# A change to a kernel

A Trainium2 kernel in raw Bass for eight cores. Each change is traced through the code before it is run; then its result is given, and at the end why.

## The inputs

From the reference program:

~~~python
kernel_name = 'mk_macaron_d1_jaxref_1024_02a5f0'
def setup_inputs(seed: int = 0):
    np.random.seed(seed)
    _w = jnp.asarray
    def _L0_attn_setup():
        import jax, jax.numpy as jnp
        import numpy as np
        D_MODEL = 1024
        N_HEADS = 16
        HEAD_DIM = D_MODEL // N_HEADS
        key = jax.random.key(seed)
        ks = jax.random.split(key, 9)
        B, T = (2, 2048)
        s = 1.0 / np.sqrt(D_MODEL)
        x = jax.random.normal(ks[0], (B, T, D_MODEL), dtype=jnp.float32)
        Wq = jax.random.uniform(ks[1], (D_MODEL, D_MODEL), jnp.float32, -s, s)
        bq = jax.random.uniform(ks[2], (D_MODEL,), jnp.float32, -s, s)
        Wk = jax.random.uniform(ks[3], (D_MODEL, D_MODEL), jnp.float32, -s, s)
        bk = jax.random.uniform(ks[4], (D_MODEL,), jnp.float32, -s, s)
        Wv = jax.random.uniform(ks[5], (D_MODEL, D_MODEL), jnp.float32, -s, s)
        bv = jax.random.uniform(ks[6], (D_MODEL,), jnp.float32, -s, s)
        Wp = jax.random.uniform(ks[7], (D_MODEL, D_MODEL), jnp.float32, -s, s)
        bp = jax.random.uniform(ks[8], (D_MODEL,), jnp.float32, -s, s)
        return {'x': x, 'Wq': Wq, 'bq': bq, 'Wk': Wk, 'bk': bk, 'Wv': Wv, 'bv': bv, 'Wp': Wp, 'bp': bp}
    _L0_attn_in = _L0_attn_setup()
    def _L0_ffn_setup():
        import jax, jax.numpy as jnp
        import numpy as np
        E = 8
        K = 2
        D = 1024
        B, N = (4, 4096)
        DC = 512
        key = jax.random.key(seed)
        ks = jax.random.split(key, 6)
        x = jax.random.normal(ks[0], (B, N, D), jnp.float32)
        cond = jax.random.normal(ks[1], (B, N, DC), jnp.float32)
        mask = jnp.ones((B, N), jnp.float32)
        W_shared = jax.random.normal(ks[2], (D, D), jnp.float32) * 0.02
        W_expert = jax.random.normal(ks[3], (D, D), jnp.float32) * 0.02
        W_gate = jax.random.normal(ks[4], (D, E - 1), jnp.float32) * 0.02
        bias = jnp.zeros((D,), jnp.float32)
        return dict(x=x, cond=cond, mask=mask, W_shared=W_shared, W_expert=W_expert, W_gate=W_gate, bias=bias)
    _L0_ffn_in = _L0_ffn_setup()
    _d = {
        "L0_attn_x": _L0_attn_in["x"],
        "L0_attn_Wq": _L0_attn_in["Wq"],
        "L0_attn_bq": _L0_attn_in["bq"],
        "L0_attn_Wk": _L0_attn_in["Wk"],
        "L0_attn_bk": _L0_attn_in["bk"],
        "L0_attn_Wv": _L0_attn_in["Wv"],
        "L0_attn_bv": _L0_attn_in["bv"],
        "L0_attn_Wp": _L0_attn_in["Wp"],
        "L0_attn_bp": _L0_attn_in["bp"],
        "L0_ffn_cond": _L0_ffn_in["cond"],
        "L0_ffn_mask": _L0_ffn_in["mask"],
        "L0_ffn_W_shared": _L0_ffn_in["W_shared"],
        "L0_ffn_W_expert": _L0_ffn_in["W_expert"],
        "L0_ffn_W_gate": _L0_ffn_in["W_gate"],
        "L0_ffn_bias": _L0_ffn_in["bias"],
    }
    _x0 = _d["L0_attn_x"]
    _d["L0_attn_x"] = jax.random.normal(jax.random.fold_in(jax.random.key(seed), 1), (16, 2048, 1024), dtype=_x0.dtype)
    del _x0
    return _d
~~~

## The kernel

This version passes the check below. Parts that the changes do not touch are left out, as marked.

~~~python
import contextlib
import numpy as np
import concourse.bass as bass
import concourse.mybir as mybir
from concourse.bass_utils import run_bass_kernel_spmd
F32 = mybir.dt.float32
BF16 = mybir.dt.bfloat16
AF = mybir.ActivationFunctionType
ALU = mybir.AluOpType
AX = mybir.AxisListType
D = 1024
SEQ = 2048
NSEQ = 2
NCHUNK = 8
NTILE = 32
DCN = 8
HPN = 8
EPS = 1e-5
SCALE = 0.125
BOUND = -0.55 * SCALE
NXA = 6
NXC = 8
NXN = 4
NQK = 4
NST = 6
QUADS_HP = 20
NQUAD = NSEQ * HPN * QUADS_HP
def quad(k):
    hpg, r = divmod(k, QUADS_HP)
    s, hp = divmod(hpg, HPN)
    c = 0
    while r >= 2 * (c + 1):
        r -= 2 * (c + 1)
        c += 1
    return s, hp, c, 2 * r, hpg * 4 + c
def is_first(k):
    return quad(k)[3] == 0
def is_end(k):
    s, hp, c, j, u = quad(k)
    return j == 4 * c + 2
def is_diag(k):
    s, hp, c, j, u = quad(k)
    return j >= 4 * c
def k_off(c, j):
    return max(0, j - 4 * c) * 128
def ffn_order(l, i):
    out = []
    for t in range(4):
        for h in range(2):
            out.append(("f", l, 4 * i + t, h))
        if t:
            out.append(("sx", l, 4 * i + t - 1))
    out.append(("sx", l, 4 * i + 3))
    return out
def qkv_order(i):
    return ([("q", i, hp) for hp in range(HPN)] + [("k", i, hp) for hp in range(HPN)]
            + [("v", 4 * i + t, h) for t in range(4) for h in range(2)])
def a_order():
    parts = [[], []]
    o = parts[0]
# ... lines 61 to 84 left out
    for i in range(1, 9):
        if i == 5:
            o = parts[1]
        x = qkv_order(i - 1)
        aux = {k: [] for k in range(24)}
        if i < 8:
            aux[1].append(("r", 1, i))
            for t in range(4):
                aux[2 + t].append(("a", 1, 4 * i + t))
                aux[6 + t].append(("t", 1, 4 * i + t))
        if i < 7:
            for t in range(4):
                aux[4 + t].append(("ld", 4 * i + 4 + t))
                aux[8 + t].append(("st", 4 * i + 4 + t))
                aux[13 + t].append(("a", 0, 4 * i + 4 + t))
                aux[16 + t].append(("t", 0, 4 * i + 4 + t))
            aux[12].append(("r", 0, i + 1))
            aux[20].append(("ga", 0, i + 1))
            aux[22].append(("gb", 0, i + 1))
        for k, e in enumerate(x):
# ... lines 105 to 109 left out
            if k == 9:
                o.append(("n", 0, i - 1))
            if k == 17:
                o.append(("n", 1, i - 1))
        if i in (4, 8):
            o += [("b1", i // 4 - 1), ("b2", i // 4 - 1)]
        if i < 7:
            o += ffn_order(0, i + 1)
    return parts
def c_order():
    parts = [[], []]
    for i in range(9):
        o = parts[0] if i < 4 else parts[1]
        if i < 8:
            if i in (0, 4):
                o += [("ol", i)] + [("xl", 4 * i + t) for t in range(4)]
            for t in range(4):
                for h in range(2):
                    o.append(("p", 4 * i + t, h))
                    if i and t + h == 1:
                        o.append(("gb" if t else "ga", 1, i - 1))
            if i not in (3, 7):
                o += [("ol", i + 1)]
        rest = [("r", 2, i)] + [("a", 2, 4 * i + t) for t in range(4)] if i < 8 else []
        trs = [("t", 2, 4 * i + t) for t in range(4)] if i < 8 else []
        if i == 8:
            o += [("ga", 1, 7), ("gb", 1, 7)]
        if i:
            for e in ffn_order(1, i - 1):
                o.append(e)
                if e[0] == "f" and rest:
                    o.append(rest.pop(0))
        o += rest + trs
        if i < 7 and i + 1 != 4:
            o += [("xl", 4 * i + 4 + t) for t in range(4)]
    return parts
HEAVY = ("q", "k", "v", "f", "p")
def merge(quads, other, lead, tail):
    out = []
    weight = sum(e[0] in HEAVY for e in other)
    n, done, pos = len(quads) - tail, 0, 0
    while pos < len(other) and done < lead:
        done += other[pos][0] in HEAVY
        out.append(other[pos])
        pos += 1
    base = done
    for m, k in enumerate(quads):
        out.append(("qd", k))
        if k and is_end(k - 1):
            out.append(("oe", quad(k - 1)[4]))
        if k >= 3 and is_end(k - 3):
            out.append(("os", quad(k - 3)[4]))
        if k % QUADS_HP == 1 and (k // QUADS_HP + 1) % HPN:
            out.append(("al", k // QUADS_HP + 1))
        want = min(weight, base + (weight - base) * (m + 1) / n)
        while pos < len(other) and (done < want or other[pos][0] not in HEAVY):
            if other[pos][0] in HEAVY and done + 0.5 > want:
                break
            done += other[pos][0] in HEAVY
            out.append(other[pos])
            pos += 1
        if is_diag(k):
            out.append(("mk", k))
        if k and is_end(k - 1):
            out.append(("bc", quad(k - 1)[4]))
        if pos == len(other) and k // QUADS_HP == HPN - 1 and ("al", HPN) not in out:
            out.append(("al", HPN))
    assert pos == len(other)
    return out
def make_order():
    a0, a1 = a_order()
    c0, c1 = c_order()
    half = NQUAD // 2
    o = a0 + [("al", 0)]
    o += merge(range(half), a1, 6, 12)
    o += merge(range(half, NQUAD), c0, 0, 2)
    last = quad(NQUAD - 1)[4]
    o += [("qd", NQUAD), ("oe", last), ("bc", last), ("os", last)]
    return o + c1
ORDER = make_order()
SHARED = {}
# ... lines 191 to 194 left out
XNUSE = {}
# ... lines 196 to 198 left out
XNENTRY = {v: k for k, v in XNUSE.items()}
def qk_n(i, hp, is_k):
    return 16 * i + 8 * is_k + hp
def build_program():
    nc = bass.Bass("TRN2", target_bir_lowering=False)
    x_in = nc.dram_tensor("x", [NSEQ * SEQ, D], F32, kind="ExternalInput").ap()
    out = nc.dram_tensor("out", [NSEQ * SEQ, D], F32, kind="ExternalOutput").ap()
    wts = nc.dram_tensor("wts", [D, D], F32, kind="ExternalInput").ap()
    wte = nc.dram_tensor("wte", [D, D], F32, kind="ExternalInput").ap()
    wtq = nc.dram_tensor("wtq", [D, D], F32, kind="ExternalInput").ap()
    wtk = nc.dram_tensor("wtk", [D, D], F32, kind="ExternalInput").ap()
    wtv = nc.dram_tensor("wtv", [D, D], F32, kind="ExternalInput").ap()
    wtp = nc.dram_tensor("wtp", [D, D], F32, kind="ExternalInput").ap()
    wg = nc.dram_tensor("wg", [D, 7], F32, kind="ExternalInput").ap()
    b_q = nc.dram_tensor("b_q", [1, D], F32, kind="ExternalInput").ap()
    b_k = nc.dram_tensor("b_k", [1, D], F32, kind="ExternalInput").ap()
    b_v = nc.dram_tensor("b_v", [1, D], F32, kind="ExternalInput").ap()
    b_p = nc.dram_tensor("b_p", [1, D], F32, kind="ExternalInput").ap()
    b_f = nc.dram_tensor("b_f", [1, D], F32, kind="ExternalInput").ap()
    x1d = nc.dram_tensor("x1d", [NTILE, 128, D], F32, kind="Internal").ap()
    qd = nc.dram_tensor("qd", [NSEQ, HPN, 128, SEQ], BF16, kind="Internal").ap()
    kd = nc.dram_tensor("kd", [NSEQ, HPN, 128, SEQ], BF16, kind="Internal").ap()
    vd = nc.dram_tensor("vd", [NSEQ, 16, 128, D], BF16, kind="Internal").ap()
    od = nc.dram_tensor("od", [NSEQ, 4, HPN, 128, 512], BF16, kind="Internal").ap()
    with contextlib.ExitStack() as st:
        def sb(name, shape, dt):
            return st.enter_context(nc.sbuf_tensor(name, shape, dt))
        def sem(name):
            return st.enter_context(nc.semaphore(name))
        WF = sb("WF", [128, DCN, D], BF16)
        WP = sb("WP", [128, DCN, D], BF16)
        WQKV = sb("WQKV", [128, 3, DCN, D], BF16)
        WGT = sb("WGT", [128, DCN, 7], BF16)
        WGS = sb("WGS", [128, DCN, 7], F32)
        BQ = sb("BQ", [128, DCN], F32)
        BK = sb("BK", [128, DCN], F32)
        BV = sb("BV", [128, D], BF16)
        BP = sb("BP", [128, D], BF16)
        BF = sb("BF", [128, D], BF16)
        TRI = sb("TRI", [128, 128], BF16)
        IDE = sb("IDE", [128, 128], BF16)
        ONES = sb("ONES", [128, 128], BF16)
        SEL = sb("SEL", [128, 2, 128], BF16)
        BD = sb("BD", [128, 2, 32], BF16)
        ATT = sb("ATT", [128, 2, 3 * SEQ], BF16)
        PT = sb("PT", [128, 2, 4, 512], BF16)
        OS = sb("OS", [128, 2, 512], F32)
        DSB = sb("DSB", [128, 2, 512], BF16)
        LNR = sb("LNR", [128, 512], F32)
        RR = sb("RR", [128, 2, 512], F32)
        OTT = sb("OTT", [128, 2, 512], BF16)
        XC = sb("XC", [128, NXA, D], F32)
        XN = sb("XN", [128, NXN, D], BF16)
        XT1 = sb("XT1", [128, DCN, 512], BF16)
        XT2 = sb("XT2", [128, 2, DCN, 512], BF16)
        QKS = sb("QKS", [128, NQK, 512], BF16)
        SQ = sb("SQ", [128, 8, 512], BF16)
        VST = sb("VST", [128, 2, D], BF16)
        BNS = sb("BNS", [128, 2, 12], F32)
        MV = sb("MV", [128, 3, 2, 4, 2], F32)
        LV = sb("LV", [128, 3, 4], F32)
        RS = sb("RS", [128, 3, 2, 4], F32)
        GM = sb("GM", [128, 4], F32)
        GD = sb("GD", [128, 4, 8], F32)
        GE = sb("GE", [128, 4, 8], F32)
        G8 = sb("G8", [128, 4, 8], F32)
        GT = sb("GT", [128, 4], F32)
        GR = sb("GR", [128, 4], F32)
        GW = sb("GW", [128, 4, 2], F32)
        GG = sb("GG", [128, 4], F32)
        NQN = sb("NQN", [128, 2, 4], F32)
        NM = sb("NM", [128, 2], F32)
        NV = sb("NV", [128, 1], F32)
        DG = sb("DG", [128, 128], BF16)
        MB = sb("MB", [128, NSEQ, 4, 2], F32)
        PS = st.enter_context(nc.psum_tensor("PS", [128, 8, 512], F32))
        S_BANK, O_BANK, D_BANK, SH_BANK = 0, 4, 5, 6
        OTC = WQKV[:, 0, :, :].rearrange("p c (b f) -> p b c f", b=2)
        XCC = WQKV[:, 1:3, :, :].bitcast(F32).rearrange("p a c f -> p (a c) f").rearrange(
            "p (n m) f -> p n (m f)", n=NXC)
        STG = ATT[:, :, :].bitcast(F32).rearrange("p a f -> p (a f)").rearrange("p (n f) -> p n f", n=NST)
        BST = XT2[:, :, :, :].bitcast(F32).rearrange("p a c f -> p (a c f)").rearrange("p (n f) -> p n f", n=4)
        def xtile(l, n):
            return XC[:, n % NXA, :] if l < 2 else XCC[:, n % NXC, :]
        def sbank(e):
            return PS[:, SH_BANK + SHARED[e][0], :]
# ... lines 285 to 293 left out
        d_v = [sem("d_v%d" % i) for i in range(2)]
        d_al = [sem("d_al%d" % i) for i in range(2)]
        d_os = [sem("d_os%d" % i) for i in range(2)]
        d_ol = [sem("d_ol%d" % i) for i in range(2)]
# ... lines 298 to 300 left out
        p_pv = sem("p_values")
# ... lines 302 to 305 left out
        v_mk = sem("v_mask")
# ... lines 307 to 312 left out
        a_ex = sem("a_exp")
# ... lines 314 to 317 left out
        def filled(e, entry):
            b, m = SHARED[entry]
            e.wait_ge(p_sh[b], m + 1)
        def read_out(e, entry):
            b, m = SHARED[entry]
            e.wait_ge(r_sh[b], m + 1)
        def was_filled(instr, entry):
            instr.then_inc(p_sh[SHARED[entry][0]], 1)
        def was_read(instr, entry):
            instr.then_inc(r_sh[SHARED[entry][0]], 1)
        def diag_units(k):
            full, r = divmod(k, QUADS_HP)
            n = 16 * full
            for kk in range(k - r, k):
                n += 2 * is_diag(kk)
            return n
        def gpsimd_program(e):
            n = 0
            def const(instr):
                nonlocal n
                instr.then_inc(g_c, 1)
                n += 1
                e.wait_ge(g_c, n)
            const(e.memset(TRI[:, :], 0.0))
            const(e.affine_select(out=TRI[:, :], in_=TRI[:, :], compare_op=ALU.is_gt,
                                  fill=1.0, base=0, pattern=[[-1, 128]], channel_multiplier=1))
            const(e.memset(IDE[:, :], 0.0))
            const(e.affine_select(out=IDE[:, :], in_=IDE[:, :], compare_op=ALU.not_equal,
                                  fill=1.0, base=0, pattern=[[-1, 128]], channel_multiplier=1))
            const(e.memset(ONES[:, :], 1.0))
            const(e.memset(SEL[:, :, :], 0.0))
            const(e.memset(SEL[0:64, 0, 0:64], 1.0 / 32))
            const(e.memset(SEL[64:128, 0, 64:128], 1.0 / 32))
            const(e.memset(SEL[0:32, 1, 0:64], 1.0 / 32))
            const(e.memset(SEL[64:96, 1, 64:128], 1.0 / 32))
            const(e.memset(BD[:, :, :], 0.0))
            for b in range(2):
                const(e.memset(BD[0:64, b, 2 * b:2 * b + 1], 1.0))
                const(e.memset(BD[64:128, b, 2 * b + 1:2 * b + 2], 1.0))
            const(e.memset(GE[:, :, :], 0.0))
            assert n == G_CONST
            done = 0
            for en in ORDER:
                if en[0] == "a" and en[1] != 1:
                    l, m = en[1], en[2]
                    e.wait_ge(v_c, V_CONST)
                    e.wait_ge(v_a[l], m + 1)
                    x = xtile(l, m)
                    e.tensor_tensor(x, x, BF[:, :], ALU.add).then_inc(g_b[l], 1)
                elif en[0] == "xl":
                    m = en[1]
                    e.wait_ge(d_xc[m % NXC], 16 * (m // NXC + 1))
                    x = xtile(2, m)
                    e.tensor_tensor(x, x, BP[:, :], ALU.add).then_inc(g_b[1], 1)
                elif en[0] in ("q", "k"):
                    m = qk_n(en[1], en[2], en[0] == "k")
                    read_out(e, en)
                    if m >= 8:
                        filled(e, ("n", (m // 8 - 1) % 2, (m // 8 - 1) // 2))
                    q = QKS[:, m % NQK, :]
                    e.tensor_tensor(SQ[:, m % 8, :], q, q, ALU.mult).then_inc(g_sq, 1)
                elif en[0] == "bc":
                    u = en[1]
                    e.wait_ge(a_rc, u + 1)
                    e.wait_ge(v_oe, u + 1)
                    if u >= 2:
                        e.wait_ge(d_os[u % 2], 16 * (u // 2))
                    e.tensor_tensor(OTT[:, u % 2, :], OS[:, u % 2, :], RR[:, u % 2, :],
                                    ALU.mult).then_inc(g_ot, 1)
        G_CONST = 16
        V_CONST = 3
        def sync_program(e):
# ... lines 390 to 396 left out
            for en in ORDER:
# ... lines 398 to 433 left out
                elif en[0] == "v" and en[2] == 1:
# ... lines 435 to 437 left out
                    e.dma_start(out=vd[m // 16, m % 16], in_=VST[:, m % 2, :]).then_inc(d_v[m % 2], 16)
                elif en[0] == "al":
                    hpg = en[1]
                    s, hp = divmod(hpg, HPN)
                    if hp == 0:
                        last = qk_n(4 * s + 3, HPN - 1, 1)
                        for b in range(NQK):
                            e.wait_ge(d_qk[b], 16 * ((last - b) // NQK + 1))
                        for b in range(2):
                            e.wait_ge(d_v[b], 16 * 8 * (s + 1))
                    if hpg == 0:
                        e.wait_ge(a_wc, 32)
                    if hpg >= 2:
                        e.wait_ge(p_pv, QUADS_HP * (hpg - 1))
                    a = ATT[:, hpg % 2, :]
                    e.dma_start(out=a[:, 0:SEQ], in_=qd[s, hp]).then_inc(d_al[hpg % 2], 16)
                    e.dma_start(out=a[:, SEQ:2 * SEQ], in_=kd[s, hp]).then_inc(d_al[hpg % 2], 16)
                    e.dma_start(out=a[:, 2 * SEQ:3 * SEQ].rearrange("p (j f) -> p j f", j=16),
                                in_=vd[s, :, :, hp * 128:(hp + 1) * 128].rearrange(
                                    "j p f -> p j f")).then_inc(d_al[hpg % 2], 16)
                elif en[0] == "os":
                    u = en[1]
                    hpg, c = divmod(u, 4)
                    s, hp = divmod(hpg, HPN)
                    e.wait_ge(g_ot, u + 1)
                    e.dma_start(out=od[s, c, hp], in_=OTT[:, u % 2, :]).then_inc(d_os[u % 2], 16)
                elif en[0] == "ol":
                    i = en[1]
                    s, c = divmod(i, 4)
                    u = (s * HPN + HPN - 1) * 4 + c
# ... lines 468 to 472 left out
                    e.dma_start(out=OTC[:, i % 2, :, :],
                                in_=od[s, c].rearrange("h p f -> p h f")).then_inc(d_ol[i % 2], 16)
# ... lines 475 to 483 left out
        def tensor_program(e):
            e.wait_ge(g_c, G_CONST)
            e.wait_ge(v_c, V_CONST)
            def bank_free(en):
                b, m = SHARED[en]
                if m:
                    e.wait_ge(r_sh[b], m)
            def scores(k):
                s, hp, c, j, u = quad(k)
                a = ATT[:, (s * HPN + hp) % 2, :]
                if k % QUADS_HP == 0:
                    hpg = s * HPN + hp
                    e.wait_ge(d_al[hpg % 2], 48 * (hpg // 2 + 1))
                for m in range(2):
                    off = k_off(c, j + m)
                    if k:
                        e.wait_ge(a_ex, 2 * (k - 1) + m + 1)
                    for h in range(2):
                        i = e.matmul(PS[:, S_BANK + 2 * m + h, off:512],
                                     a[64 * h:64 * h + 64, SEQ + (j + m) * 128:SEQ + (j + m + 1) * 128],
                                     a[64 * h:64 * h + 64, c * 512 + off:(c + 1) * 512],
                                     start=True, stop=True)
                    i.then_inc(p_qk, 1)
            def values(k):
                s, hp, c, j, u = quad(k)
                end = 4 * c + 3
                a = ATT[:, (s * HPN + hp) % 2, :]
                e.wait_ge(a_ex, 2 * k + 2)
                if is_diag(k):
                    e.wait_ge(v_mk, diag_units(k) + 2)
                if j == 0 and u:
                    e.wait_ge(v_oe, u)
                for m in range(2):
                    off = k_off(c, j + m)
                    v = 2 * SEQ + (j + m) * 128
                    for h in range(2):
                        e.matmul(PS[64 * h:64 * h + 64, O_BANK, off:512],
                                 a[:, v + 64 * h:v + 64 * h + 64], PT[:, k % 2, 2 * m + h, off:512],
                                 start=(j + m == 0), stop=(j + m == end))
                for m in range(2):
                    off = k_off(c, j + m)
                    for h in range(2):
                        g = 2 * h + (m if c else 0)
                        i = e.matmul(PS[32 * g:32 * g + 32, D_BANK, off:512], ONES[:, 0:32],
                                     PT[:, k % 2, 2 * m + h, off:512],
                                     start=(j == 0 and (m == 0 or c > 0)),
                                     stop=(j + m >= end - (1 if c else 0)))
                i.then_inc(p_pv, 1)
            for en in ORDER:
                kind = en[0]
                if kind == "qd":
# ... lines 535 to 537 left out
                    if k:
                        values(k - 1)
# ... lines 540 to 608 left out
                elif kind == "bc":
# ... lines 610 to 612 left out
                    was_filled(e.matmul(sbank(en), SEL[:, 0 if u % 4 else 1, :], DSB[:, u % 2, :],
# ... lines 614 to 626 left out
        def vector_program(e):
            nch = 0
            def step(instr):
                nonlocal nch
                instr.then_inc(v_ch, 1)
                nch += 1
                e.wait_ge(v_ch, nch)
            def stats(l, n):
                i, t = divmod(n, 4)
                x = xtile(l, n)
                e.bn_stats(BNS[:, n % 2, 0:6], x[:, 0:512])
                step(e.bn_stats(BNS[:, n % 2, 6:12], x[:, 512:1024]))
                e.bn_aggr(MV[:, l, i % 2, t, :], BNS[:, n % 2, :]).then_inc(v_s[l], 1)
# ... lines 640 to 645 left out
            for en in ORDER:
# ... lines 647 to 728 left out
                elif kind == "n":
                    w, i = en[1], en[2]
                    filled(e, en)
                    was_read(e.reduce_max(NQN[:, w, i % 4:i % 4 + 1], sbank(en), axis=AX.X), en)
                elif kind == "b1":
                    read_out(e, ("n", 1, 4 * en[1] + 3))
                    step(e.tensor_reduce(NM[:, :], NQN[:, :, :], axis=AX.X, op=ALU.max))
                    step(e.tensor_scalar(NV[:, :], NM[:, 0:1], NM[:, 1:2], BOUND, ALU.add, ALU.mult))
                    e.tensor_scalar(DG[:, :], IDE[:, :], NV[:, 0:1], None, ALU.mult).then_inc(v_dg, 1)
                elif kind == "b2":
                    s = en[1]
                    filled(e, en)
                    i = e.tensor_reduce(MB[:, s, :, :],
# ... lines 742 to 744 left out
                elif kind == "mk":
                    k = en[1]
                    s, hp, c, j, u = quad(k)
                    for m in range(2):
                        off = k_off(c, j + m)
                        e.wait_ge(a_ex, 2 * k + m + 1)
                        p = PT[:, k % 2, 2 * m:2 * m + 2, off:off + 128]
                        e.tensor_tensor(p, p, TRI[:, :].unsqueeze(1).broadcast_to([128, 2, 128]),
                                        ALU.mult).then_inc(v_mk, 1)
                elif kind == "oe":
                    u = en[1]
                    k = (u // 4) * QUADS_HP + (2, 6, 12, 20)[u % 4]
                    e.wait_ge(p_pv, k)
# ... lines 758 to 771 left out
        def scalar_program(e):
            nch = 0
            for en in ORDER:
# ... lines 775 to 792 left out
                elif kind == "qd" and en[1] < NQUAD:
                    k = en[1]
                    s, hp, c, j, u = quad(k)
                    if k == 0 or k == NQUAD // 2:
                        read_out(e, ("b2", s))
                    for m in range(2):
                        off = k_off(c, j + m)
                        e.wait_ge(p_qk, 2 * k + m + 1)
                        if k >= 2:
                            e.wait_ge(p_pv, k - 1)
                        e.activation(PT[:, k % 2, 2 * m:2 * m + 2, off:512],
                                     PS[:, S_BANK + 2 * m:S_BANK + 2 * m + 2, off:512], AF.Exp,
                                     bias=MB[:, s, hp % 4, hp // 4:hp // 4 + 1], scale=SCALE).then_inc(a_ex, 1)
# ... lines 806 to 815 left out
        EPSC = EPS
# ... lines 817 to 823 left out
_NC_CACHE = {}
def _get_nc():
    if "nc" not in _NC_CACHE:
        _NC_CACHE["nc"] = build_program()
    return _NC_CACHE["nc"]
# ... lines 829 to 848 left out
    return np.concatenate(outs, axis=0)
def kernel(**inputs):
    return run_sharded(inputs["L0_attn_x"], inputs)
~~~

## The check

Each version is built for the chip and then run in the instruction-level simulator with its race detector on. The run must end, and the outputs must be finite and agree with the reference within bounds. A version can fail by a data race, a semaphore race, a deadlock, NaN or inf, wrong values, a read of memory that it has not written, or a refusal by the build. The simulator fills memory that was never written with NaN and refuses most reads of bytes that still belong to an earlier tile. The race detector takes semaphore waits and drains, with what follows from them, as order. Queue order serves between TensorE's matmuls and transposes, except in the row-tile case below; on another engine it does not order a compute instruction's write after an earlier compute instruction's read, whatever the distance. It also counts as data races, when nothing orders them, two engines on one PSUM bank and 32-partition quadrant, reads included; two matmuls from different row tiles of one tiling mode into one bank and quadrant; and two Pool instructions in which different Q7 cores both read or both write the same 16 partitions, the cores being counted from each operand's start partition. A wait on an engine's compute instruction covers its earlier compute instructions. Most reads of SBUF or PSUM bytes last written under another tensor's name are refused, padding included.

## Change 1, to the kernel above

~~~diff
--- before.py
+++ after.py
@@ -23,24 +23,32 @@
 NXN = 4
 NQK = 4
 NST = 6
-QUADS_HP = 20
-NQUAD = NSEQ * HPN * QUADS_HP
-def quad(k):
-    hpg, r = divmod(k, QUADS_HP)
-    s, hp = divmod(hpg, HPN)
-    c = 0
-    while r >= 2 * (c + 1):
-        r -= 2 * (c + 1)
-        c += 1
-    return s, hp, c, 2 * r, hpg * 4 + c
-def is_first(k):
-    return quad(k)[3] == 0
+QUADS = [(i // 4, i % 4, hp, j, i * HPN + hp) for i in range(NCHUNK) for hp in range(HPN)
+         for j in range(0, 4 * (i % 4) + 4, 2)]
+NQUAD = len(QUADS)
+NUNIT = NCHUNK * HPN
+START = [0] * (NUNIT + 1)
+DIAG = [0] * (NQUAD + 1)
+for _k, _q in enumerate(QUADS):
+    START[_q[4] + 1] = _k + 1
+    DIAG[_k + 1] = DIAG[_k] + 2 * (_q[3] >= 4 * _q[1])
+LAG = 2
+RING = 10240
+LOC, PRED = [], []
+for _u in range(NUNIT):
+    _size = 512 + 1024 * (_u // HPN % 4 + 1)
+    _best = None
+    for _pos in [0] + [e for _, e in LOC[-4:]]:
+        if _pos + _size <= RING:
+            _v = max([-1, _u - 4] + PRED[-1:] + [v for v in range(_u) if LOC[v][0] < _pos + _size and _pos < LOC[v][1]])
+            if _best is None or _v < _best[0]:
+                _best = (_v, _pos)
+    LOC.append((_best[1], _best[1] + _size))
+    PRED.append(_best[0])
 def is_end(k):
-    s, hp, c, j, u = quad(k)
-    return j == 4 * c + 2
+    return 0 <= k < NQUAD and k + 1 == START[QUADS[k][4] + 1]
 def is_diag(k):
-    s, hp, c, j, u = quad(k)
-    return j >= 4 * c
+    return 0 <= k < NQUAD and DIAG[k + 1] > DIAG[k]
 def k_off(c, j):
     return max(0, j - 4 * c) * 128
 def ffn_order(l, i):
@@ -56,8 +64,7 @@
     return ([("q", i, hp) for hp in range(HPN)] + [("k", i, hp) for hp in range(HPN)]
             + [("v", 4 * i + t, h) for t in range(4) for h in range(2)])
 def a_order():
-    parts = [[], []]
-    o = parts[0]
+    o = []
     o += [("ld", n) for n in range(4)]
     o += [("wl", j) for j in range(NST)]
     o += [("st", n) for n in range(4)] + [("r", 0, 0)] + [("a", 0, n) for n in range(4)]
@@ -82,110 +89,130 @@
         if e[0] == "f":
             j = cast.pop(0)
             o += [("wc", j), ("wl", j + NST)]
-    for i in range(1, 9):
-        if i == 5:
-            o = parts[1]
-        x = qkv_order(i - 1)
+    for i in range(NCHUNK):
         aux = {k: [] for k in range(24)}
-        if i < 8:
-            aux[1].append(("r", 1, i))
+        if i < 7:
+            aux[1].append(("r", 1, i + 1))
             for t in range(4):
-                aux[2 + t].append(("a", 1, 4 * i + t))
-                aux[6 + t].append(("t", 1, 4 * i + t))
-        if i < 7:
+                aux[2 + t].append(("a", 1, 4 * i + 4 + t))
+                aux[6 + t].append(("t", 1, 4 * i + 4 + t))
+        if i < 6:
             for t in range(4):
-                aux[4 + t].append(("ld", 4 * i + 4 + t))
-                aux[8 + t].append(("st", 4 * i + 4 + t))
-                aux[13 + t].append(("a", 0, 4 * i + 4 + t))
-                aux[16 + t].append(("t", 0, 4 * i + 4 + t))
-            aux[12].append(("r", 0, i + 1))
-            aux[20].append(("ga", 0, i + 1))
-            aux[22].append(("gb", 0, i + 1))
-        for k, e in enumerate(x):
+                aux[4 + t].append(("ld", 4 * i + 8 + t))
+                aux[8 + t].append(("st", 4 * i + 8 + t))
+                aux[13 + t].append(("a", 0, 4 * i + 8 + t))
+                aux[16 + t].append(("t", 0, 4 * i + 8 + t))
+            aux[12].append(("r", 0, i + 2))
+            aux[20].append(("ga", 0, i + 2))
+            aux[22].append(("gb", 0, i + 2))
+        for k, e in enumerate(qkv_order(i)):
             o.append(e)
             if cast:
                 j = cast.pop(0)
                 o += [("wc", j), ("wl", j + NST)]
             o += aux[k]
             if k == 9:
-                o.append(("n", 0, i - 1))
+                o.append(("n", 0, i))
             if k == 17:
-                o.append(("n", 1, i - 1))
-        if i in (4, 8):
-            o += [("b1", i // 4 - 1), ("b2", i // 4 - 1)]
+                o.append(("n", 1, i))
+            if k == 19:
+                o.append(("b1", i))
+            if k == 21:
+                o.append(("b2", i))
+        if i < 6:
+            o += ffn_order(0, i + 2)
+    return o
+def c_order():
+    o = []
+    for i in range(NCHUNK):
+        before, after = [], []
+        if i == 0:
+            o += [("xl", t) for t in range(4)]
+        if i:
+            f = ffn_order(1, i - 1)
+            half = len(f) // 2 if i == 7 else 0
+            before, after = f[:half], f[half:]
+            if i == 7:
+                before = [("ga", 1, 6), ("gb", 1, 6)] + before
+        if i in (0, 7):
+            o += [("ol", i)]
+        o += before
+        for t in range(4):
+            for h in range(2):
+                o.append(("p", 4 * i + t, h))
+                if 0 < i < 7 and t + h == 1:
+                    o.append(("gb" if t else "ga", 1, i - 1))
+        if i < 6:
+            o += [("ol", i + 1)]
+        rest = [("r", 2, i)] + [("a", 2, 4 * i + t) for t in range(4)]
+        for e in after:
+            o.append(e)
+            if e[0] == "f" and rest:
+                o.append(rest.pop(0))
+        o += rest + [("t", 2, 4 * i + t) for t in range(4)]
         if i < 7:
-            o += ffn_order(0, i + 1)
-    return parts
-def c_order():
-    parts = [[], []]
-    for i in range(9):
-        o = parts[0] if i < 4 else parts[1]
-        if i < 8:
-            if i in (0, 4):
-                o += [("ol", i)] + [("xl", 4 * i + t) for t in range(4)]
-            for t in range(4):
-                for h in range(2):
-                    o.append(("p", 4 * i + t, h))
-                    if i and t + h == 1:
-                        o.append(("gb" if t else "ga", 1, i - 1))
-            if i not in (3, 7):
-                o += [("ol", i + 1)]
-        rest = [("r", 2, i)] + [("a", 2, 4 * i + t) for t in range(4)] if i < 8 else []
-        trs = [("t", 2, 4 * i + t) for t in range(4)] if i < 8 else []
-        if i == 8:
-            o += [("ga", 1, 7), ("gb", 1, 7)]
-        if i:
-            for e in ffn_order(1, i - 1):
-                o.append(e)
-                if e[0] == "f" and rest:
-                    o.append(rest.pop(0))
-        o += rest + trs
-        if i < 7 and i + 1 != 4:
             o += [("xl", 4 * i + 4 + t) for t in range(4)]
-    return parts
+    return o + [("ga", 1, 7), ("gb", 1, 7)] + ffn_order(1, 7)
 HEAVY = ("q", "k", "v", "f", "p")
-def merge(quads, other, lead, tail):
+def make_order():
+    other = a_order() + c_order()
     out = []
-    weight = sum(e[0] in HEAVY for e in other)
-    n, done, pos = len(quads) - tail, 0, 0
-    while pos < len(other) and done < lead:
-        done += other[pos][0] in HEAVY
-        out.append(other[pos])
-        pos += 1
-    base = done
-    for m, k in enumerate(quads):
+    state = {"k": 0, "avail": 0, "acc": 0.0, "al": 0, "before": 0}
+    def loads():
+        u = state["al"]
+        while u < NUNIT and START[u + 1] <= state["avail"] and START[PRED[u] + 1] <= max(0, state["k"] - LAG):
+            out.append(("al", u))
+            u += 1
+        state["al"] = u
+    def step():
+        k = state["k"]
+        state["k"] += 1
         out.append(("qd", k))
-        if k and is_end(k - 1):
-            out.append(("oe", quad(k - 1)[4]))
-        if k >= 3 and is_end(k - 3):
-            out.append(("os", quad(k - 3)[4]))
-        if k % QUADS_HP == 1 and (k // QUADS_HP + 1) % HPN:
-            out.append(("al", k // QUADS_HP + 1))
-        want = min(weight, base + (weight - base) * (m + 1) / n)
-        while pos < len(other) and (done < want or other[pos][0] not in HEAVY):
-            if other[pos][0] in HEAVY and done + 0.5 > want:
-                break
-            done += other[pos][0] in HEAVY
-            out.append(other[pos])
-            pos += 1
-        if is_diag(k):
-            out.append(("mk", k))
-        if k and is_end(k - 1):
-            out.append(("bc", quad(k - 1)[4]))
-        if pos == len(other) and k // QUADS_HP == HPN - 1 and ("al", HPN) not in out:
-            out.append(("al", HPN))
-    assert pos == len(other)
+        v = k - LAG
+        if is_end(v):
+            out.append(("oe", QUADS[v][4]))
+        if is_diag(k - 1):
+            out.append(("mk", k - 1))
+        loads()
+        return [("bc", QUADS[v][4])] if is_end(v) else []
+    heavy = [e[0] in HEAVY for e in other]
+    first = other.index(("v", 3, 1))
+    end = len(other) - 1
+    left = 24
+    while left:
+        left -= heavy[end]
+        end -= 1
+    total = sum(heavy[first + 1:end + 1])
+    p = hold = 0
+    late = []
+    def flush():
+        nonlocal late
+        out.extend(late)
+        late = [("os", e[1]) for e in late if e[0] == "bc"]
+    for n, e in enumerate(other):
+        if e[0] == "ol":
+            while ("os", HPN * e[1] + HPN - 1) not in out:
+                if not late:
+                    late = step()
+                flush()
+        out.append(e)
+        if e[0] in HEAVY:
+            flush()
+        if e[0] == "v" and e[1] % 4 == 3 and e[2] == 1:
+            state["avail"] = START[HPN * (e[1] // 4) + HPN]
+            loads()
+            hold, state["before"] = 3, START[HPN * (e[1] // 4)]
+        if n > first and heavy[n]:
+            p += 1
+            hold -= 1
+            todo = NQUAD - state["k"]
+            rate = todo / max(1, total - p + 1)
+            state["acc"] = min(state["acc"] + rate, 2.0)
+            while state["acc"] >= 1 and state["k"] < state["avail"] and (
+                    hold <= 0 or state["k"] < state["before"]):
+                state["acc"] -= 1
+                late += step()
     return out
-def make_order():
-    a0, a1 = a_order()
-    c0, c1 = c_order()
-    half = NQUAD // 2
-    o = a0 + [("al", 0)]
-    o += merge(range(half), a1, 6, 12)
-    o += merge(range(half, NQUAD), c0, 0, 2)
-    last = quad(NQUAD - 1)[4]
-    o += [("qd", NQUAD), ("oe", last), ("bc", last), ("os", last)]
-    return o + c1
 ORDER = make_order()
 SHARED = {}
 for _e in ORDER:
@@ -218,8 +245,8 @@
     x1d = nc.dram_tensor("x1d", [NTILE, 128, D], F32, kind="Internal").ap()
     qd = nc.dram_tensor("qd", [NSEQ, HPN, 128, SEQ], BF16, kind="Internal").ap()
     kd = nc.dram_tensor("kd", [NSEQ, HPN, 128, SEQ], BF16, kind="Internal").ap()
-    vd = nc.dram_tensor("vd", [NSEQ, 16, 128, D], BF16, kind="Internal").ap()
-    od = nc.dram_tensor("od", [NSEQ, 4, HPN, 128, 512], BF16, kind="Internal").ap()
+    vd = nc.dram_tensor("vd", [NSEQ, HPN, 128, 16, 128], BF16, kind="Internal").ap()
+    od = nc.dram_tensor("od", [NCHUNK, HPN, 128, 512], BF16, kind="Internal").ap()
     with contextlib.ExitStack() as st:
         def sb(name, shape, dt):
             return st.enter_context(nc.sbuf_tensor(name, shape, dt))
@@ -240,7 +267,7 @@
         ONES = sb("ONES", [128, 128], BF16)
         SEL = sb("SEL", [128, 2, 128], BF16)
         BD = sb("BD", [128, 2, 32], BF16)
-        ATT = sb("ATT", [128, 2, 3 * SEQ], BF16)
+        ATT = sb("ATT", [128, NST * 2 * D], BF16)
         PT = sb("PT", [128, 2, 4, 512], BF16)
         OS = sb("OS", [128, 2, 512], F32)
         DSB = sb("DSB", [128, 2, 512], BF16)
@@ -266,20 +293,30 @@
         GR = sb("GR", [128, 4], F32)
         GW = sb("GW", [128, 4, 2], F32)
         GG = sb("GG", [128, 4], F32)
-        NQN = sb("NQN", [128, 2, 4], F32)
-        NM = sb("NM", [128, 2], F32)
+        NQN = sb("NQN", [128, 2, NCHUNK], F32)
+        NM = sb("NM", [128, 1], F32)
         NV = sb("NV", [128, 1], F32)
         DG = sb("DG", [128, 128], BF16)
-        MB = sb("MB", [128, NSEQ, 4, 2], F32)
+        MB = sb("MB", [128, NCHUNK, 4, 2], F32)
         PS = st.enter_context(nc.psum_tensor("PS", [128, 8, 512], F32))
         S_BANK, O_BANK, D_BANK, SH_BANK = 0, 4, 5, 6
         OTC = WQKV[:, 0, :, :].rearrange("p c (b f) -> p b c f", b=2)
         XCC = WQKV[:, 1:3, :, :].bitcast(F32).rearrange("p a c f -> p (a c) f").rearrange(
             "p (n m) f -> p n (m f)", n=NXC)
-        STG = ATT[:, :, :].bitcast(F32).rearrange("p a f -> p (a f)").rearrange("p (n f) -> p n f", n=NST)
+        STG = ATT[:, :].bitcast(F32).rearrange("p (n f) -> p n f", n=NST)
         BST = XT2[:, :, :, :].bitcast(F32).rearrange("p a c f -> p (a c f)").rearrange("p (n f) -> p n f", n=4)
         def xtile(l, n):
             return XC[:, n % NXA, :] if l < 2 else XCC[:, n % NXC, :]
+        def qtile(u):
+            return ATT[:, LOC[u][0]:LOC[u][0] + 512]
+        def ktile(u):
+            return ATT[:, LOC[u][0] + 512:(LOC[u][0] + LOC[u][1] + 512) // 2]
+        def vtile(u):
+            return ATT[:, (LOC[u][0] + LOC[u][1] + 512) // 2:LOC[u][1]]
+        def ptile(k):
+            if k % 3 < 2:
+                return PT[:, k % 3, :, :]
+            return ATT[:, RING:RING + 2048].rearrange("p (a f) -> p a f", a=4)
         def sbank(e):
             return PS[:, SH_BANK + SHARED[e][0], :]
         g_c = sem("g_const")
@@ -292,7 +329,7 @@
         d_o = [sem("d_o%d" % i) for i in range(NXC)]
         d_qk = [sem("d_qk%d" % i) for i in range(NQK)]
         d_v = [sem("d_v%d" % i) for i in range(2)]
-        d_al = [sem("d_al%d" % i) for i in range(2)]
+        d_al = [sem("d_al%d" % i) for i in range(4)]
         d_os = [sem("d_os%d" % i) for i in range(2)]
         d_ol = [sem("d_ol%d" % i) for i in range(2)]
         p_sh = [sem("p_sh%d" % i) for i in range(2)]
@@ -325,12 +362,6 @@
             instr.then_inc(p_sh[SHARED[entry][0]], 1)
         def was_read(instr, entry):
             instr.then_inc(r_sh[SHARED[entry][0]], 1)
-        def diag_units(k):
-            full, r = divmod(k, QUADS_HP)
-            n = 16 * full
-            for kk in range(k - r, k):
-                n += 2 * is_diag(kk)
-            return n
         def gpsimd_program(e):
             n = 0
             def const(instr):
@@ -435,43 +466,41 @@
                     m = en[1]
                     read_out(e, ("v", m, 0))
                     read_out(e, en)
-                    e.dma_start(out=vd[m // 16, m % 16], in_=VST[:, m % 2, :]).then_inc(d_v[m % 2], 16)
+                    e.dma_start(out=vd[m // 16, :, :, m % 16, :].rearrange("h p f -> p h f"),
+                                in_=VST[:, m % 2, :].rearrange("p (h f) -> p h f", h=HPN)).then_inc(d_v[m % 2], 16)
                 elif en[0] == "al":
-                    hpg = en[1]
-                    s, hp = divmod(hpg, HPN)
+                    u = en[1]
+                    i, hp = divmod(u, HPN)
+                    s, c = divmod(i, 4)
                     if hp == 0:
-                        last = qk_n(4 * s + 3, HPN - 1, 1)
+                        last = qk_n(i, HPN - 1, 1)
                         for b in range(NQK):
                             e.wait_ge(d_qk[b], 16 * ((last - b) // NQK + 1))
                         for b in range(2):
-                            e.wait_ge(d_v[b], 16 * 8 * (s + 1))
-                    if hpg == 0:
+                            e.wait_ge(d_v[b], 16 * 2 * (i + 1))
+                    if u == 0:
                         e.wait_ge(a_wc, 32)
-                    if hpg >= 2:
-                        e.wait_ge(p_pv, QUADS_HP * (hpg - 1))
-                    a = ATT[:, hpg % 2, :]
-                    e.dma_start(out=a[:, 0:SEQ], in_=qd[s, hp]).then_inc(d_al[hpg % 2], 16)
-                    e.dma_start(out=a[:, SEQ:2 * SEQ], in_=kd[s, hp]).then_inc(d_al[hpg % 2], 16)
-                    e.dma_start(out=a[:, 2 * SEQ:3 * SEQ].rearrange("p (j f) -> p j f", j=16),
-                                in_=vd[s, :, :, hp * 128:(hp + 1) * 128].rearrange(
-                                    "j p f -> p j f")).then_inc(d_al[hpg % 2], 16)
+                    if PRED[u] >= 0:
+                        e.wait_ge(p_pv, START[PRED[u] + 1])
+                    w = (c + 1) * 512
+                    e.dma_start(out=qtile(u), in_=qd[s, hp, :, c * 512:w]).then_inc(d_al[u % 4], 16)
+                    e.dma_start(out=ktile(u), in_=kd[s, hp, :, 0:w]).then_inc(d_al[u % 4], 16)
+                    e.dma_start(out=vtile(u).rearrange("p (j f) -> p j f", f=128),
+                                in_=vd[s, hp, :, 0:4 * c + 4, :]).then_inc(d_al[u % 4], 16)
                 elif en[0] == "os":
                     u = en[1]
-                    hpg, c = divmod(u, 4)
-                    s, hp = divmod(hpg, HPN)
                     e.wait_ge(g_ot, u + 1)
-                    e.dma_start(out=od[s, c, hp], in_=OTT[:, u % 2, :]).then_inc(d_os[u % 2], 16)
+                    e.dma_start(out=od[u // HPN, u % HPN], in_=OTT[:, u % 2, :]).then_inc(d_os[u % 2], 16)
                 elif en[0] == "ol":
                     i = en[1]
-                    s, c = divmod(i, 4)
-                    u = (s * HPN + HPN - 1) * 4 + c
+                    u = i * HPN + HPN - 1
                     e.wait_ge(d_os[u % 2], 16 * (u // 2 + 1))
                     e.wait_ge(d_os[(u - 1) % 2], 16 * ((u - 1) // 2 + 1))
                     filled(e, ("v", NTILE - 1, 1))
                     if i >= 2:
                         filled(e, ("p", 4 * (i - 2) + 3, 1))
                     e.dma_start(out=OTC[:, i % 2, :, :],
-                                in_=od[s, c].rearrange("h p f -> p h f")).then_inc(d_ol[i % 2], 16)
+                                in_=od[i].rearrange("h p f -> p h f")).then_inc(d_ol[i % 2], 16)
                 elif en[0] == "xl":
                     m = en[1]
                     filled(e, ("v", NTILE - 1, 1))
@@ -489,43 +518,42 @@
                 if m:
                     e.wait_ge(r_sh[b], m)
             def scores(k):
-                s, hp, c, j, u = quad(k)
-                a = ATT[:, (s * HPN + hp) % 2, :]
-                if k % QUADS_HP == 0:
-                    hpg = s * HPN + hp
-                    e.wait_ge(d_al[hpg % 2], 48 * (hpg // 2 + 1))
+                s, c, hp, j, u = QUADS[k]
+                q, kk = qtile(u), ktile(u)
+                if k == START[u]:
+                    e.wait_ge(d_al[u % 4], 48 * (u // 4 + 1))
                 for m in range(2):
                     off = k_off(c, j + m)
                     if k:
                         e.wait_ge(a_ex, 2 * (k - 1) + m + 1)
                     for h in range(2):
                         i = e.matmul(PS[:, S_BANK + 2 * m + h, off:512],
-                                     a[64 * h:64 * h + 64, SEQ + (j + m) * 128:SEQ + (j + m + 1) * 128],
-                                     a[64 * h:64 * h + 64, c * 512 + off:(c + 1) * 512],
+                                     kk[64 * h:64 * h + 64, (j + m) * 128:(j + m + 1) * 128],
+                                     q[64 * h:64 * h + 64, off:512],
                                      start=True, stop=True)
                     i.then_inc(p_qk, 1)
             def values(k):
-                s, hp, c, j, u = quad(k)
+                s, c, hp, j, u = QUADS[k]
                 end = 4 * c + 3
-                a = ATT[:, (s * HPN + hp) % 2, :]
+                vv = vtile(u)
                 e.wait_ge(a_ex, 2 * k + 2)
                 if is_diag(k):
-                    e.wait_ge(v_mk, diag_units(k) + 2)
+                    e.wait_ge(v_mk, DIAG[k + 1])
                 if j == 0 and u:
                     e.wait_ge(v_oe, u)
                 for m in range(2):
                     off = k_off(c, j + m)
-                    v = 2 * SEQ + (j + m) * 128
+                    v = (j + m) * 128
                     for h in range(2):
                         e.matmul(PS[64 * h:64 * h + 64, O_BANK, off:512],
-                                 a[:, v + 64 * h:v + 64 * h + 64], PT[:, k % 2, 2 * m + h, off:512],
+                                 vv[:, v + 64 * h:v + 64 * h + 64], ptile(k)[:, 2 * m + h, off:512],
                                  start=(j + m == 0), stop=(j + m == end))
                 for m in range(2):
                     off = k_off(c, j + m)
                     for h in range(2):
                         g = 2 * h + (m if c else 0)
                         i = e.matmul(PS[32 * g:32 * g + 32, D_BANK, off:512], ONES[:, 0:32],
-                                     PT[:, k % 2, 2 * m + h, off:512],
+                                     ptile(k)[:, 2 * m + h, off:512],
                                      start=(j == 0 and (m == 0 or c > 0)),
                                      stop=(j + m >= end - (1 if c else 0)))
                 i.then_inc(p_pv, 1)
@@ -535,8 +563,8 @@
                     k = en[1]
                     if k < NQUAD:
                         scores(k)
-                    if k:
-                        values(k - 1)
+                    if LAG <= k < NQUAD + LAG:
+                        values(k - LAG)
                 elif kind == "t":
                     l, n = en[1], en[2]
                     r = XNUSE[("a", l, n)] % NXN
@@ -610,7 +638,7 @@
                     u = en[1]
                     bank_free(en)
                     e.wait_ge(v_oe, u + 1)
-                    was_filled(e.matmul(sbank(en), SEL[:, 0 if u % 4 else 1, :], DSB[:, u % 2, :],
+                    was_filled(e.matmul(sbank(en), SEL[:, 0 if u // HPN % 4 else 1, :], DSB[:, u % 2, :],
                                         start=True, stop=True), en)
                 elif kind == "p":
                     n, h = en[1], en[2]
@@ -729,32 +757,31 @@
                 elif kind == "n":
                     w, i = en[1], en[2]
                     filled(e, en)
-                    was_read(e.reduce_max(NQN[:, w, i % 4:i % 4 + 1], sbank(en), axis=AX.X), en)
+                    was_read(e.reduce_max(NQN[:, w, i:i + 1], sbank(en), axis=AX.X), en)
                 elif kind == "b1":
-                    read_out(e, ("n", 1, 4 * en[1] + 3))
-                    step(e.tensor_reduce(NM[:, :], NQN[:, :, :], axis=AX.X, op=ALU.max))
-                    step(e.tensor_scalar(NV[:, :], NM[:, 0:1], NM[:, 1:2], BOUND, ALU.add, ALU.mult))
+                    i = en[1]
+                    read_out(e, ("n", 1, i))
+                    step(e.tensor_reduce(NM[:, :], NQN[:, 1, i // 4 * 4:i + 1], axis=AX.X, op=ALU.max))
+                    step(e.tensor_scalar(NV[:, :], NQN[:, 0, i:i + 1], NM[:, 0:1], BOUND, ALU.add, ALU.mult))
                     e.tensor_scalar(DG[:, :], IDE[:, :], NV[:, 0:1], None, ALU.mult).then_inc(v_dg, 1)
                 elif kind == "b2":
-                    s = en[1]
                     filled(e, en)
-                    i = e.tensor_reduce(MB[:, s, :, :],
+                    i = e.tensor_reduce(MB[:, en[1], :, :],
                                         sbank(en)[:, 0:128].rearrange("p (a r) -> p a r", r=32)[:, :, 0:4].rearrange(
                                             "p a (b h) -> p a b h", h=2), axis=AX.X, op=ALU.min)
                     was_read(i, en)
                 elif kind == "mk":
                     k = en[1]
-                    s, hp, c, j, u = quad(k)
+                    c, j = QUADS[k][1], QUADS[k][3]
                     for m in range(2):
                         off = k_off(c, j + m)
                         e.wait_ge(a_ex, 2 * k + m + 1)
-                        p = PT[:, k % 2, 2 * m:2 * m + 2, off:off + 128]
+                        p = ptile(k)[:, 2 * m:2 * m + 2, off:off + 128]
                         e.tensor_tensor(p, p, TRI[:, :].unsqueeze(1).broadcast_to([128, 2, 128]),
                                         ALU.mult).then_inc(v_mk, 1)
                 elif kind == "oe":
                     u = en[1]
-                    k = (u // 4) * QUADS_HP + (2, 6, 12, 20)[u % 4]
-                    e.wait_ge(p_pv, k)
+                    e.wait_ge(p_pv, START[u + 1])
                     if u >= 2:
                         e.wait_ge(g_ot, u - 1)
                         filled(e, ("bc", u - 2))
@@ -792,17 +819,17 @@
                     e.activation(GE[:, :, 0:7], GD[:, :, 0:7], AF.Exp).then_inc(a_ge, 1)
                 elif kind == "qd" and en[1] < NQUAD:
                     k = en[1]
-                    s, hp, c, j, u = quad(k)
-                    if k == 0 or k == NQUAD // 2:
-                        read_out(e, ("b2", s))
+                    s, c, hp, j, u = QUADS[k]
+                    if k == START[u // HPN * HPN]:
+                        read_out(e, ("b2", u // HPN))
                     for m in range(2):
                         off = k_off(c, j + m)
                         e.wait_ge(p_qk, 2 * k + m + 1)
-                        if k >= 2:
-                            e.wait_ge(p_pv, k - 1)
-                        e.activation(PT[:, k % 2, 2 * m:2 * m + 2, off:512],
+                        if k > LAG:
+                            e.wait_ge(p_pv, k - LAG)
+                        e.activation(ptile(k)[:, 2 * m:2 * m + 2, off:512],
                                      PS[:, S_BANK + 2 * m:S_BANK + 2 * m + 2, off:512], AF.Exp,
-                                     bias=MB[:, s, hp % 4, hp // 4:hp // 4 + 1], scale=SCALE).then_inc(a_ex, 1)
+                                     bias=MB[:, u // HPN, hp % 4, hp // 4:hp // 4 + 1], scale=SCALE).then_inc(a_ex, 1)
                 elif kind == "bc":
                     u = en[1]
                     filled(e, en)
~~~

### Trace

**Step 1. Hunks in order.**
- Constants: `QUADS`, `START`, `DIAG`, `LAG = 2` and the ring allocator `LOC`/`PRED` over `RING = 10240` replace `quad`.
- `a_order`: one list, index shifted by one, with `b1`/`b2` per chunk at positions 19 and 21.
- `c_order`: one list, with `ol`, `xl` and ffn items moved.
- `make_order`: one merged order. `qd`, `oe`, `mk`, `al`, `bc` and `os` are emitted by `step`, `loads` and `flush`.
- `vd` and `od` layouts. `ATT` is flat, 12288 columns. `NQN`, `NM` and `MB` are per chunk. `d_al` has four semaphores.
- New `qtile`, `ktile`, `vtile` and `ptile`; the third P slot is in `ATT`.
- Sync: `v` store, `al`, `os`, `ol`. Tensor: `scores`, `values` with lag 2, `SEL` index. Vector: `n`, `b1`, `b2`, `mk`, `oe`. Scalar: exp.
- The omitted parts of a_order, run_sharded and the engine programs are not guessed at.

**Step 2. Quad table.** A unit with c = 0, 1, 2, 3 has 2, 4, 6, 8 quads, and each chunk has 8 units. So START[8] = 16, START[16] = 48, START[24] = 96, START[25] = 104 and START[32] = 160. NQUAD is 320, equal to the old 2·8·20. `DIAG[k+1]` equals the old `diag_units(k) + 2`.

**Step 3. Tile bounds.** Size is 512 + 1024(c+1). For LOC (0, 1536): q is 0..512, k is 512..1024, v is 1024..1536. For c = 3 at base 0: q 512, k 512..2560, v 2560..4608. `ptile(2)` is ATT 10240..12288, which ends exactly at the tensor's end and lies outside the ring.

**Step 4. Three P slots.** Does exp k overwrite a P that values(k-3) still reads? `if k > LAG: e.wait_ge(p_pv, k - LAG)`: exp 3 waits for 1, exp 100 for 98, which is values(97). That closes it. For k = 2 the bytes were staging. `al` 0 has `e.wait_ge(a_wc, 32)`, then d_al, p_qk and exp follow in a chain.

**Step 5. V layout.** The store views `vd[s, :, :, m % 16, :]` as p h f, [128, 8, 128], matching VST. The load `vd[s, hp, :, 0:4c+4, :]` is [128, 4c+4, 128], matching `vtile`. Each chunk puts two stores on each d_v, so `16 * 2 * (i + 1)` is right.

**Step 6. Bias.** `b1` i reads NQN[:, 0, i] and NQN[:, 1, 4s..i], all written by earlier Vector `n` items. `read_out(e, ("n", 1, i))` covers them. The next NM write follows stepped reads. MB[i] is read by exp after `read_out(e, ("b2", u // HPN))`, and `b2` i precedes the `v` item that raises `avail`. A per-chunk bias covers every key a chunk sees.

**Step 7. Vector and PE order with lag 2.** qd k carries values(k-2), and mk(k-1) is issued just after qd k, so values(v) finds mk(v) one quad earlier. `oe` of unit u comes after qd START[u+1]+1, which carries that unit's last values. The next unit's values with j = 0 come at the following qd. No cycle here. For the tail, the `ol` 7 loop steps k through 320 and 321, and `LAG <= k < NQUAD + LAG` runs values 318 and 319.

**Step 8. When is `al` u in the order relative to qd START[u]?** `loads` emits it once `START[PRED[u] + 1] <= max(0, state["k"] - LAG)`. `step` appends `("qd", k)` with no test that the unit's `al` has gone out. If PRED[u] ≤ u-2, START[u-1] ≤ START[u]-2 holds, so `al` precedes qd START[u]. If PRED[u] = u-1, `al` comes only after qd START[u]+1. Does the allocator ever give u-1?

**Step 9. Allocator by hand, chunks 0 and 1.** Candidates are 0 and the ends of the last four units; the first lowest value wins.
- Size 1536: u0 0, u1 1536, u2 3072, u3 4608 (PRED -1); u4 0 (0); u5 6144 (1); u6 1536 (2); u7 7680 (3).
- Size 2560: u8 3072 (4); u9 0 (6); u10 5632 (7); u11 2560 (8); u12 0 (9); u13 5120 (10); u14 7680 (10); u15 2560 (11).

All are at most u-3.

**Step 10. Chunk 2, size 3584.**
- u16: at 0 it meets u15, at 5120 u13 and u14 but not u15, so 5120..8704, PRED 14.
- u17: 0..3584, PRED 15.
- u18: ends 10240, 5120, 8704, 3584. Position 5120 meets u16, so 5120..8704, PRED 16.
- u19: 0..3584, PRED 17.
- u20: ends 8704, 3584, 8704, 3584. 0 gives 19, 3584 gives 18, so 3584..7168, PRED 18.
- u21: 0, PRED 19. u22: 3584..7168, PRED 20. u23: 0..3584, PRED 21.

All are at most u-2.

**Step 11. Chunk 3, size 4608.**
- u24: ends 7168, 3584, 7168, 3584. 0..4608 meets u23, value 23. 3584..8192 meets u22 but not u23, which ends at 3584, value 22. 7168 would reach 11776, beyond 10240. So u24 is 3584..8192, PRED 22.
- u25: ends of u21..u24 are 3584, 7168, 3584, 8192. 0..4608 meets u24 because 3584 < 4608, value 24. 3584 meets u24, value 24. 7168 and 8192 do not fit. So u25 is 0..4608 with PRED[25] = 24 = u-1.

**Step 12. Consequence at u25.** `loads` needs START[25] = 104 ≤ state k - 2, so `al` 25 is emitted only after qd 105.
- On PE, qd 104 runs `scores(104)` first, with `k == START[u]`: `e.wait_ge(d_al[u % 4], 48 * (u // 4 + 1))`, which is d_al[1] ≥ 336. Units 1, 5, ..., 21 supply 6·48 = 288. Only `al` 25 supplies the rest.
- On sync, `al` 25 has `e.wait_ge(p_pv, START[PRED[u] + 1])`, p_pv ≥ 104. The 104th increment is values(103), run in qd 105 on PE, behind scores(104).

PE waits for sync and sync waits for PE. Every schedule reaches this, since both are program-order waits. Even an earlier `al` 25 would keep the p_pv wait.

**Step 13. Remaining places.** d_al reuse: PRED ≥ u-4 forces the earlier count first. Ring overwrites wait on p_pv for every overlapped unit. `qk` and `v` stores cannot overrun the d_qk or d_v counts, provided the unseen slot-reuse waits hold. The `SEL` index `u // HPN % 4` follows c. `od[i]` as p h f matches OTC.

**Step 14. Weighing.** No printed line up to quad 103 shows a race or wrong data. The circular wait at the second unit of chunk 3 is certain and independent of timing. The forecast is a hang there.

Verdict before the run: it deadlocks (chance of passing: 4 in 100).

### Result

The version deadlocked.

~~~text
DeadlockException: Deadlock detected!
simulate(): machine quiescent with 5 timeline(s) still parked — deadlock:
  Core 0: PE waits for SP, SP waits for ACT, ACT waits for PE.
  Core 0: PE is stuck at I-4025 (EventSemaphore, just before kernel.py:530): d_al1 (Sem144) is 288 and must be >= 336. SP I-17134 (DMACopy, kernel.py:486) would add 16, but comes 3 instructions after I-17131, where SP is stuck; 29 more instructions would add to it.
  Core 0: SP is stuck at I-17131 (EventSemaphore, just before kernel.py:463): r_sh1 (Sem154) is 124 and must be >= 125. ACT I-14926 (Activation, kernel.py:838) would add 1, but comes 14 instructions after I-14912, where ACT is stuck; 167 more instructions would add to it.
  Core 0: ACT is stuck at I-14912 (EventSemaphore, just before kernel.py:830): p_scores (Sem155) is 208 and must be >= 209. PE I-4028 (Matmult, kernel.py:530) would add 1, but comes 3 instructions after I-4025, where PE is stuck; 431 more instructions would add to it.
  Core 0: PL is stuck at I-18270 (EventSemaphore, just before kernel.py:409): r_sh1 (Sem154) is 124 and must be >= 125. ACT I-14926 (Activation, kernel.py:838) would add 1, but comes 14 instructions after I-14912, where ACT is stuck; 167 more instructions would add to it.
  Core 0: DVE is stuck at I-12102 (EventSemaphore, just before kernel.py:749): p_sh1 (Sem152) is 124 and must be >= 125. PE I-4050 (Matmult, kernel.py:610) would add 1, but comes 25 instructions after I-4025, where PE is stuck; 167 more instructions would add to it.
~~~

## Trying a fix

Steps 11 and 12 found this: PE at line 530 holds `d_al1` at 288, needing 336 from `al` 25; ACT's 209 is the first score of quad 104, and SP's `r_sh1` wait precedes that load. `PRED[25]` = 24 must fall; chunk 7 needs the same guarantee.

~~~diff
--- before.py
+++ after.py
@@ -39,5 +39,5 @@
     _size = 512 + 1024 * (_u // HPN % 4 + 1)
     _best = None
-    for _pos in [0] + [e for _, e in LOC[-4:]]:
+    for _pos in [0] + ([e for _, e in LOC[-4:]] if _u // HPN % 4 < 2 else [RING - _size]):
         if _pos + _size <= RING:
             _v = max([-1, _u - 4] + PRED[-1:] + [v for v in range(_u) if LOC[v][0] < _pos + _size and _pos < LOC[v][1]])
~~~

Large units alternate between both ring ends: u24 takes 5632..10240 with PRED 22, u25 takes 0..4608 with PRED 23. Recounted through the second sequence, u48 and u49 get 46 and 47, u56 and u57 get 54 and 55; no PRED exceeds u-2. Tiles stay inside 10240 and all overlap waits remain. The main risk is a fault after quad 103 in left-out slot-reuse code; a pass is likelier. Chance of passing: 77 in 100.

The patched version passed the check.

The run confirms that the load wait was the only fault this check could find; the patched version was not run on a chip. The patch cures it: the allocation itself changes, and no wait or check is loosened. It gives up free placement at neighbours' ends for chunks with c of 2 or 3. "no PRED exceeds u-2" is false for unit 0, whose -1 is u-1; it means no wait.

## Why change 1 failed

The rule comes from the code: a unit's load may not wait on the unit just before it, because values run two quads behind scores and the last values of that unit are issued behind the new unit's first scores. In the earlier kernel `al` waited for `QUADS_HP * (hpg - 1)`, the head pair two back, whose values had all been issued by then. A chip would hang likewise: the Trainium skill's hang page lists unsatisfiable waits as a cause.

The trace in hindsight. Steps 8, 11 and 12 decided it. The allocations of steps 9 to 11 recount correctly; only units 0 and 1, whose -1 means no wait, fall outside step 9's "at most u-3". Step 2 is false in "`DIAG[k+1]` equals the old `diag_units(k) + 2`": the two have the same role for a diagonal quad, but the quads are in a new order, and k = 4 gives 10 against 6.

Step 12 is false on the cycle met: "PE waits for sync and sync waits for PE. Every schedule reaches this". The message has PE on SP, SP on ACT, ACT on PE; SP had not reached the `p_pv` wait. That wait closes a second cycle on the same load, shown by the code, not run.

Step 13 rested on unseen slot-reuse waits. The patched version's pass finds no fault in them, nor in the P slots, V layout or bias (steps 4 to 6), in the simulator only.

To carry over. When a ring allocator sets which earlier unit a load must wait for, run it by hand through each size change, and check that a unit never waits for its direct predecessor when that unit's values are issued behind the new unit's first scores.
